# A change to a kernel

A Trainium2 kernel in raw Bass. Each change is traced through the code before it is run; then its result is given, and at the end why.

## The inputs

The reference program's inputs, by name, type and shape:

~~~text
L0_attn_x: float32 [8, 512, 128]
L0_attn_w_qkv: float32 [128, 384]
L0_attn_w_out: float32 [128, 128]
L0_attn_b_out: float32 [128]
L0_attn_mask_logits: float32 [5]
L0_ffn_Wr: float32 [8, 128]
L0_ffn_br: float32 [8]
L0_ffn_W1: float32 [8, 512, 128]
L0_ffn_b1: float32 [8, 512]
L0_ffn_W2: float32 [8, 128, 512]
L0_ffn_b2: float32 [8, 128]
L0_ffn_gamma: float32 [128]
L0_ffn_beta: float32 [128]
~~~

## The kernel

This version passes the check below. Parts that the changes do not touch are left out, as marked.

~~~python
from contextlib import ExitStack
import numpy as np
import concourse.bass as bass
from concourse import mybir
from concourse.alu_op_type import AluOpType as ALU
ACT = mybir.ActivationFunctionType
F32 = mybir.dt.float32
F32R = mybir.dt.float32r
BF16 = mybir.dt.bfloat16
I32 = mybir.dt.int32
U32 = mybir.dt.uint32
X = mybir.AxisListType.X
NB = 8
SCALE = 1.0 / np.sqrt(8.0)
EPS = 1e-5
MAGIC = 0x5F3759DF
HS = 32
STEPS = HS * NB
LAG = 15
T_XIN, T_Q, T_K, T_FIRST, T_HALF, T_V, T_MX = -40, -36, -34, -25, 4, 13, 11
T_PV = LAG + 3
T_OE = T_PV + 7
T_OL, T_REC, T_RB, T_XB = T_OE + 26, T_OE + 30, T_OE + 32, T_OE + 33
T_NORM, T_OUT, T_LN, T_NEWT = 60, 64, 66, 68
T_X1, T_ROUTE, T_GAP, T_W, T_ONE = 71, 73, 74, 76, 76
T_RANK = 78
T_TABLE = T_RANK + 3
T_FILL, SPARE_AT = 10, (121, 153)
GROUPS = ((0, 6), (6, 8))
TR, RP = 256, 2
TILES = [(2 * 512 * (hi - lo) + 8 * (TR - 1)) // TR for lo, hi in GROUPS]
SPARE = [n - 2 * 512 * (hi - lo) // TR for n, (lo, hi) in zip(TILES, GROUPS)]
REGION = [512 * (hi - lo) for lo, hi in GROUPS]
ALL_TILES = sum(TILES)
UNITS = 2 * ALL_TILES
PLAIN = 2 * TILES[0]
GROUP_OF = [0] * 6 + [1] * 2
SENDS = [(HS * b + 80, 1 if b in (5, 7) else 2) for b in range(NB)]
T_B = STEPS + 2
D_Y = 3
Y_FREE = -(-(STEPS + T_PV + 1 - T_B - D_Y) // 2)
T_XT, T_LOAD, T_WLOAD, T_YE, T_ZT = -3, -9, -4, 2 + D_Y, 3 + D_Y
C_AT = [T_B + 2 * (TILES[0] - 1) + T_ZT + 4 + 5 * k for k in range(6)]
C_AT += [max(C_AT[5] + 14, T_B + 2 * (ALL_TILES - 1) + T_ZT + 2) + 3 * k for k in range(2)]
C_STAGES = ("load", "sum", "sd0", "rs0", "norm0", "res", "sd1", "rs1", "norm1", "store")
C_APART = [dict(zip(C_STAGES, at)) for at in ((0, 8, 9, 10, 11, 12, 13, 14, 16, 17), (0, 1, 1, None, None, 2, 3, 3, 4, 5))]
G_END = C_AT[7] + 6
XB, WB, ZB = 4, 5, 3
class Once:
    def __init__(self, engine):
        self.engine, self.passed = engine, {}
    def wait_ge(self, sem, n):
        if n > self.passed.get(id(sem), 0):
            self.engine.wait_ge(sem, n)
            self.passed[id(sem)] = n
def batch_at(G, offset):
    b, rest = divmod(G - offset, HS)
    return b if rest == 0 and 0 <= b < NB else None
def group_at(G, offset):
    n, rest = divmod(G - offset, 8)
    return n if rest == 0 and 0 <= n < 4 * NB else None
def tile_at(G, offset):
    i, rest = divmod(G - T_B - offset, 2)
    return i if rest == 0 and 0 <= i < ALL_TILES else None
def step_at(G, offset):
    u = G - offset
    return u if 0 <= u < STEPS else None
TICKS = range(T_XIN, G_END)
def ring_order():
    uses = []
    for G in TICKS:
        u = step_at(G, LAG)
        if u is not None:
            uses += [("t", 2 * u), ("t", 2 * u + 1)]
        for name, at in (("q", T_Q), ("k", T_K), ("v", T_V)):
            if batch_at(G, at) is not None:
                uses.append((name, batch_at(G, at)))
        if group_at(G, T_MX) is not None:
            uses.append(("mx", group_at(G, T_MX)))
        for half in range(2):
            if batch_at(G, T_OUT + half) is not None:
                uses.append(("out", 2 * batch_at(G, T_OUT + half) + half))
        if batch_at(G, T_RANK) is not None:
            uses.append(("rank", batch_at(G, T_RANK)))
        if tile_at(G, T_XT) is not None:
            uses.append(("x", tile_at(G, T_XT)))
        if tile_at(G, T_ZT) is not None:
            uses.append(("z", tile_at(G, T_ZT)))
    return uses
def final_at(G, stage):
    return [b for b in range(NB) if C_APART[b // 6][stage] is not None and G == C_AT[b] + C_APART[b // 6][stage]]
USES = ring_order()
PLACE = {use: n for n, use in enumerate(USES)}
def build_program(nc, x, xT, wqkvT, wv, w_outT, b_out, mlog, wrT, br, w1T, w2T, biasT, gamma, beta,
                  basis, center, ident_c, tri_c, base_c, table_c, betaT, out):
    with ExitStack() as ctx:
        def sb(name, shape, dt=F32):
            return ctx.enter_context(nc.sbuf_tensor(name, shape, dt))
        def psum(name, shape):
            return ctx.enter_context(nc.psum_tensor(name, shape, F32))
        def sem(name):
            return ctx.enter_context(nc.semaphore(name))
        def sems(name, n):
            return [sem(f"{name}{i}") for i in range(n)]
        def dram(name, shape, dt=F32):
            return nc.dram_tensor(name, shape, dt, kind="Internal").ap()
        pe, act, dve, pool, sp = nc.tensor, nc.scalar, nc.vector, nc.gpsimd, nc.sync
        d_first, d_v, d_out_w, d_rest, d_id = (sem(f"d_{n}") for n in ("first", "v", "out_w", "rest", "id"))
        d_raw, d_ws, d_plain, d_bias = sems("d_raw", 2), sem("d_ws"), sem("d_plain"), sem("d_bias")
        d_x = sems("d_x", 4)
        d_qw, d_q0, d_q1, d_ow, d_ol, d_dl, d_rw, d_rl = (
            sems(f"d_{n}", 2) for n in ("qw", "q0", "q1", "ow", "ol", "dl", "rw", "rl"))
        d_fill, d_fb, d_send = sem("d_fill"), sems("d_fb", 4), sems("d_send", 2)
        d_w, d_xb, d_yd = sems("d_w", WB), sems("d_xb", XB), sems("d_yd", ZB)
        d_yc, d_fin = sems("d_yc", 12), sems("d_fin", 4)
        s_ones, s_eps, s_idr, s_tri, s_zero, s_sig, s_cm, s_fold, s_set, s_whi, s_wlo = (
            sem(f"s_{n}") for n in ("ones", "eps", "idr", "tri", "zero", "sig", "cm", "fold", "set", "whi", "wlo"))
        s_clear = sems("s_clear", 2)
        p_qk, p_v, p_mx, p_out, p_rank, p_x, p_z = (
            sem(f"p_{n}") for n in ("qk", "v", "mx", "out", "rank", "x", "z"))
        s_s, s_max, s_t, s_exp, s_pv, s_oe = (sem(f"s_{n}") for n in ("s", "max", "t", "exp", "pv", "oe"))
# ... lines 122 to 124 left out
        s_bn, s_mv, s_rs, s_x1, s_lg, s_top, s_idx, s_idf, s_one, s_gap, s_gexp, s_den, s_wa = (
            sem(f"s_{n}") for n in ("bn", "mv", "rs", "x1", "lg", "top", "idx", "idf", "one", "gap",
                                    "gexp", "den", "wa"))
        s_oh, s_pos, s_base, s_tab, s_nil = sem("s_oh"), sem("s_pos"), sem("s_base"), sem("s_tab"), sem("s_nil")
        s_xh, s_xl, s_b2, s_h, s_relu, s_hh, s_y, s_ye, s_z = (
            sem(f"s_{n}") for n in ("xh", "xl", "b2", "h", "relu", "hh", "y", "ye", "z"))
        s_hl = sem("s_hl")
        s_f, s_x1b, s_n0, s_cent, s_f2, s_fin = (sem(f"s_{n}") for n in ("f", "x1b", "n0", "cent", "f2", "fin"))
        s_cbn, s_cmv, s_sd, s_crs, s_nm = (sems(f"s_{n}", 2) for n in ("cbn", "cmv", "sd", "crs", "nm"))
        psS = [psum(f"psS{i}", [128, 2, 512]) for i in range(2)]
        psT = [psum(f"psT{i}", [128, 512]) for i in range(3)]
        psO = psum("psO", [128, 512])
        ident = sb("ident", [128, 128])
        CW = sb("CW", [128, 136])
# ... lines 139 to 145 left out
        ml = sb("ml", [128, 8])
        epsb = sb("epsb", [128, 1])
        tri, ones = sb("tri", [128, 128], BF16), sb("ones", [128, 128], BF16)
        bT = sb("bT", [128, 1])
        base0, base = sb("base0", [128, 2, 8]), sb("base", [128, 2, 8])
        TC = sb("TC", [128, 12 + 64 + 31 + 8])
        fill = sb("fill", [128, 512])
        QK = [sb(f"QK{i}", [128, 4, 2, 512], F32R) for i in range(2)]
        P = sb("P", [128, 12, 512])
        X1 = sb("X1", [128, 8, 4, 128])
        bias = sb("bias", [128, 8, 8])
        W = [sb(f"W{i}", [128, 2056], F32R) for i in range(WB)]
        BT = [[w[:, c:c + 5].bitcast(F32) for w in W] for c in (2048, 1024)]
        W1 = [[w[:, c:c + 1024] for w in W] for c in (1024, 0)]
        W2 = [w[:, 1032:1544].bitcast(F32) for w in W]
        rw = sb("rw", [128, 2, 1024])
        Vp = [sb(f"V{i}", [128, 1040]) for i in range(2)]
        V = [v[:, 0:1024].rearrange("p (t h d) -> p t h d", t=4, h=16) for v in Vp]
# ... lines 164 to 168 left out
        M = [sb(f"M{i}", [128, 4, 128], F32R) for i in range(2)]
        QT = [sb(f"QT{i}", [128, 512], F32R) for i in range(3)]
# ... lines 171 to 174 left out
        R = [sb(f"R{i}", [128, 4, 136]) for i in range(2)]
        wt, posi = sb("wt", [128, 8, 2, 4]), sb("posi", [128, 8, 2, 4], I32)
# ... lines 177 to 184 left out
        m01 = [sb(f"m01{i}", [128, 40], BF16) for i in range(2)]
        pos, sel = sb("pos", [128, 4, 8]), sb("sel", [128, 2, 4, 8])
        posf = sb("posf", [128, 8])
        nt_e, end_e = sb("nt_e", [128, 8]), sb("end_e", [128, 8])
        tcmp, tsum = sb("tcmp", [128, 31, 12]), sb("tsum", [128, 4, 31])
        tab = [sb(f"tab{i}", [128, 2, 31], I32) for i in range(2)]
        XT = [sb(f"XT{i}", [128, RP, 128]) for i in range(XB)]
        hL = [sb(f"hL{i}", [128, 512], F32R)[:] for i in range(4)]
        yT = [sb(f"yT{i}", [128, TR])[:] for i in range(2)]
        zt = [sb(f"zt{i}", [128, RP, 128]) for i in range(ZB)]
        cst = [sb(f"cst{i}", [128, 4, 6]) for i in range(2)]
        cmv = [sb(f"cmv{i}", [128, 4, 2]) for i in range(2)]
        csd, crs = ([sb(f"{n}{i}", [128, 4]) for i in range(2)] for n in ("csd", "crs"))
# ... lines 198 to 205 left out
        yc = [pf[:, 1024 * i:1024 * i + 1024].rearrange("p (c t d) -> p c t d", c=2, t=4) for i in range(3)]
        F = [pf[:, 3072 + 512 * i:3072 + 512 * i + 512].rearrange("p (t d) -> p t d", t=4) for i in range(4)]
        bs = Oe[:].rearrange("p a b -> p (a b)")
        wqk_t, cm = Oc[:, 0:256], Oc[:, 256:384]
        qk_dram = [dram(f"qk_dram{i}", (3, 128, 2, 512)) for i in range(2)]
        o_dram = [dram(f"o_dram{i}", (16, 32, 512)) for i in range(2)]
        r_dram = [dram(f"r_dram{i}", (16, 512)) for i in range(2)]
        ws = dram("ws", (8, 128, 2568))
        xs = [dram(f"xs{i}", (8 * REGION[i] + TR * SPARE[i], 128)) for i in range(2)]
        out_v = out.rearrange("b (t p) d -> b p t d", p=128)
        thr, lower, iota, iota8 = TC[:, 0:12], TC[:, 12:76], TC[:, 76:107], TC[:, 107:115]
        def rows(ap_row, n=128):
            return ap_row.partition_broadcast(n)
        def over(ap):
            return ap.unsqueeze(2).to_broadcast([128, 4, 8])
        def over_t(ap, n, t=4):
            return ap.unsqueeze(1).to_broadcast([128, t, n])
        freed_by = {"t": s_exp, "q": s_qc, "k": s_qc, "v": s_vs, "mx": s_qt, "out": s_r, "rank": s_base,
                    "x": s_xl, "z": s_z}
        def freed(use):
            name, n = use
            if name in "qk" and n == 0:
                return s_q0lo, 1 + (name == "k")
            count = {"q": 2 * n - 1, "k": 2 * n, "rank": n + 2}.get(name, n + 1)
            return freed_by[name], count
        def bank(name, n):
            return psT[PLACE[name, n] % 3]
        def head_v(b, kt, h):
            return Vp[b % 2][:, 256 * kt + 16 * h:256 * kt + 16 * h + 32]
        def h_bank(n):
            return (psS[0][:, 0, :], psS[0][:, 1, :], psS[1][:, 0, :])[n % 3]
        def y_bank(i):
            return psO[:, 0:TR] if i >= Y_FREE and (i - Y_FREE) % 2 == 0 else psS[1][:, 1, 0:TR]
        def sync_program():
            o = Once(sp)
            sp.dma_start(bs[:, 0:640], basis).then_inc(d_first, 16)
            sp.dma_start(wqk_t, wqkvT).then_inc(d_first, 16)
            sp.dma_start(ml[:, 0:5], rows(mlog)).then_inc(d_first, 16)
            sp.dma_start(xTs[0][:], xT[:, 0:512]).then_inc(d_x[0], 16)
            sp.dma_start(ident[:], ident_c).then_inc(d_id, 16)
            sp.dma_start(xTs[1][:], xT[:, 512:1024]).then_inc(d_x[1], 16)
            sp.dma_start(wvs[:], wv).then_inc(d_v, 16)
            sp.dma_start(CW[:, 0:128], center).then_inc(d_out_w, 16)
            sp.dma_start(wrs[:], wrT).then_inc(d_out_w, 16)
            sp.dma_start(woT[:], w_outT).then_inc(d_out_w, 16)
            sp.dma_start(bo[:], b_out).then_inc(d_out_w, 16)
            for e in range(2):
                sp.dma_start(rw[:, e, 0:512], w1T[:, 512 * e:512 * e + 512]).then_inc(d_raw[e], 16)
                sp.dma_start(rw[:, e, 512:1024], w2T[:, 512 * e:512 * e + 512]).then_inc(d_raw[e], 16)
            sp.dma_start(Dr[:, 0:128], tri_c).then_inc(d_rest, 16)
            sp.dma_start(brs[:], rows(br)).then_inc(d_rest, 16)
            sp.dma_start(bT[:], betaT).then_inc(d_rest, 16)
            sp.dma_start(base0[:].rearrange("p g e -> p (g e)"), rows(base_c)).then_inc(d_rest, 16)
            sp.dma_start(TC[:], rows(table_c)).then_inc(d_rest, 16)
            sp.dma_start(ga[:], rows(gamma)).then_inc(d_rest, 16)
            sp.dma_start(be[:], rows(beta)).then_inc(d_rest, 16)
            row, expert = [None] * ALL_TILES, [None] * ALL_TILES
            for G in TICKS:
                b = batch_at(G, T_XIN)
                if b is not None and b >= 2:
                    if b >= 4:
# ... lines 267 to 303 left out
                if (G - 14) % 16 == 0 and 0 <= e < 8:
                    o.wait_ge(s_wlo, 2 * e + 2)
                    sp.dma_start(ws[e][:, 0:2048], W[e % WB][:, 0:2048].bitcast(F32)).then_inc(d_ws, 16)
                    if e < 6:
                        o.wait_ge(d_plain, 16 * (e + 1))
# ... lines 309 to 313 left out
                    sp.dma_start(bias[:], biasT.rearrange("e p c -> p e c")).then_inc(d_bias, 16)
                if G == 58:
                    o.wait_ge(s_b2, 1)
                    sp.dma_start(ws[:, :, 2048:2056].rearrange("e p c -> p e c"), bias[:]).then_inc(d_bias, 16)
                if G in SPARE_AT:
                    i = SPARE_AT.index(G)
                    o.wait_ge(s_nil, 1)
                    sp.dma_start(xs[i][8 * REGION[i]:, :].rearrange("(s p r) c -> p s (r c)", p=128, r=RP),
                                 fill[:, 0:128 * RP].unsqueeze(1).to_broadcast([128, SPARE[i], 128 * RP])
                                 ).then_inc(d_fill, 16)
                b = batch_at(G, T_FILL)
                if b is not None:
                    o.wait_ge(s_nil, 1)
                    k = GROUP_OF[b]
                    r0 = 512 * (b - GROUPS[k][0])
                    dst = xs[k][0:8 * REGION[k], :].rearrange("(e w) c -> e w c", e=8)[:, r0:r0 + 512, :]
                    sp.dma_start(dst.rearrange("e (p r) c -> p e (r c)", r=4),
                                 fill[:].unsqueeze(1).to_broadcast([128, 8, 512])
                                 ).then_inc(d_fb[b % 4], 16)
                n = group_at(G, T_OE)
                if n is not None:
                    b, g = divmod(n, 4)
                    o.wait_ge(s_oe, n + 1)
                    if b >= 2 and g == 0:
# ... lines 338 to 354 left out
                if b is not None:
                    o.wait_ge(d_rw[b % 2], 16 * (b // 2 + 1))
                    o.wait_ge(s_tri, 1)
                    sp.dma_start(Dr[:], r_dram[b % 2].unsqueeze(1).to_broadcast([16, 8, 512])).then_inc(d_rl[b % 2], 16)
                i = tile_at(G, T_LOAD)
                if i is not None:
                    k = 0 if i < TILES[0] else 1
                    n = i - k * TILES[0]
                    if n == 0:
                        o.wait_ge(s_tab, 2 * (k + 1))
                        lo, hi = GROUPS[k]
                        for c in range(2):
                            o.wait_ge(d_send[c], 64 * hi)
                        o.wait_ge(d_fill, 32)
                        for b in range(lo, hi):
                            o.wait_ge(d_fb[b % 4], 16 * (b // 4 + 1))
                    if i == 0:
                        o.wait_ge(d_ws, 128)
                        o.wait_ge(d_bias, 32)
                    expert[i] = sp.value_load(tab[k][0:1, 0, n:n + 1], min_val=0, max_val=7)
                    row[i] = sp.value_load(tab[k][0:1, 1, n:n + 1], min_val=0, max_val=8 * REGION[k] + TR * SPARE[k] - TR)
                    if i >= XB:
                        o.wait_ge(p_x, i - XB + 1)
                    sp.dma_start(XT[i % XB][:].rearrange("p r c -> p (r c)"),
                                 xs[k][bass.ds(row[i], TR), :].rearrange("(p r) c -> p (r c)", r=RP)
                                 ).then_inc(d_xb[i % XB], 16)
                i = next((i for i in range(ALL_TILES) if G == T_B + 2 * i + (T_LOAD if i < WB else T_WLOAD)), None)
                if i is not None:
                    if i >= WB:
                        o.wait_ge(s_y, 2 * (i - WB) + 2)
                        o.wait_ge(s_ye, i - WB + 1)
                    if 2 * i < PLAIN:
                        sp.dma_start(W[i % WB][:].bitcast(F32),
                                     ws[bass.ds(expert[i], 1), :, 0:2056].rearrange("o p c -> p (o c)")).then_inc(d_w[i % WB], 16)
                    else:
                        o.wait_ge(d_plain, 128)
                        sp.dma_start(W[i % WB][:, 0:1544].bitcast(F32),
                                     ws[bass.ds(expert[i], 1), :, 1024:2568].rearrange("o p c -> p (o c)")).then_inc(d_w[i % WB], 16)
                i = tile_at(G, T_ZT + 1)
                if i is not None:
                    k = 0 if i < TILES[0] else 1
                    o.wait_ge(s_z, i + 1)
                    sp.dma_start(xs[k][bass.ds(row[i], TR), :].rearrange("(p r) c -> p (r c)", r=RP),
                                 zt[i % ZB][:].rearrange("p r c -> p (r c)")).then_inc(d_yd[i % ZB], 16)
                for b in final_at(G, "store"):
                    o.wait_ge(s_fin, 4 * (b + 1))
                    sp.dma_start(out_v[b], F[b % 4]).then_inc(d_fin[b % 4], 16)
            for i in range(4):
                o.wait_ge(d_fin[i], 16 * NB // 4)
        def tensor_program():
            o = Once(pe)
            def take(name, n):
                v = PLACE[name, n]
                if v >= 3:
                    o.wait_ge(*freed(USES[v - 3]))
                return psT[v % 3]
# ... lines 411 to 568 left out
        def scalar_program():
# ... lines 570 to 575 left out
            for G in TICKS:
# ... lines 577 to 635 left out
                if i is not None:
# ... lines 637 to 639 left out
                    else:
                        o.wait_ge(s_h, 2 * (i - 1))
                    act.copy(xh[i % 2], bank("x", i)[:, 0:TR]).then_inc(s_xh, 1)
                i = tile_at(G, T_YE)
                if i is not None:
                    o.wait_ge(s_y, 2 * i + 2)
                    if i >= 2:
                        o.wait_ge(p_z, i - 1)
                    act.activation(yT[i % 2], y_bank(i), ACT.Identity, bias=BT[2 * i >= PLAIN][i % WB][:, 4:5]).then_inc(s_ye, 1)
                n = G - T_B
                if 0 <= n < UNITS:
# ... lines 651 to 653 left out
                    elif n < PLAIN:
                        o.wait_ge(s_hl, n - 2)
                    elif n < PLAIN + 4:
                        o.wait_ge(s_hl, PLAIN)
                    else:
                        o.wait_ge(s_y, n - 3)
                    o.wait_ge(s_h, n + 1)
                    for m in range(2):
                        c = 2 * half + m
                        h = hF[n % 3] if n < PLAIN else hP[n % 4]
                        act.activation(h[:, TR * m:TR * m + TR], h_bank(n)[:, TR * m:TR * m + TR], ACT.Relu,
                                       bias=BT[n >= PLAIN][i % WB][:, c:c + 1]).then_inc(s_relu, 1)
                i = tile_at(G, T_ZT)
                if i is not None:
                    o.wait_ge(p_z, i + 1)
                    if i >= ZB:
                        o.wait_ge(d_yd[i % ZB], 16 * (i // ZB))
                    act.copy(zt[i % ZB][:].rearrange("p r c -> p (r c)"), bank("z", i)[:, 0:TR]).then_inc(s_z, 1)
                for b in final_at(G, "norm0"):
                    f = F[b % 4]
                    o.wait_ge(s_nm[0], b + 1)
                    for t in range(4):
                        act.activation(f[:, t, :], f[:, t, :], ACT.Identity, bias=cnm[0][:, t:t + 1],
# ... lines 677 to 688 left out
        def vector_program():
# ... lines 690 to 705 left out
            for G in TICKS:
# ... lines 707 to 778 left out
                if b is not None:
# ... lines 780 to 782 left out
                    dve.tensor_tensor(pos[:], bank("rank", b)[:, 0:32].rearrange("p (t e) -> p t e", t=4),
                                      over_t(base[:, k, :], 8), ALU.add).then_inc(s_pos, 1)
                    o.wait_ge(s_pos, 5 * b + 1)
                    dve.tensor_tensor(base[:, k, :], bank("rank", b)[:, 32:40], base[:, k, :], ALU.add).then_inc(s_base, 1)
                    dve.tensor_tensor(sel[:], oh[:], pos[:].unsqueeze(1).to_broadcast([128, 2, 4, 8]), ALU.mult
                                      ).then_inc(s_pos, 1)
                    o.wait_ge(s_pos, 5 * b + 2)
                    dve.tensor_reduce(posf[:], sel[:].rearrange("p c t e -> p (c t) e"), X, ALU.add).then_inc(s_pos, 1)
                    o.wait_ge(s_pos, 5 * b + 3)
                    dve.tensor_copy(posi[:, b].rearrange("p c t -> p (c t)"), posf[:]).then_inc(s_pos, 2)
                for k in range(2):
                    if G == HS * (GROUPS[k][1] - 1) + T_TABLE:
                        table(o, k)
                i = tile_at(G, T_XT)
                if i is not None:
                    o.wait_ge(s_xh, i + 1)
                    dve.tensor_tensor(xl[i % 2], bank("x", i)[:, 0:TR], xh[i % 2], ALU.subtract).then_inc(s_xl, 1)
                n = G - T_B
                if 0 <= n < PLAIN:
                    o.wait_ge(s_relu, 2 * n + 2)
                    if n >= 4:
                        o.wait_ge(s_y, n - 3)
                    dve.tensor_copy(hH[n % 4], hF[n % 3]).then_inc(s_hh, 1)
                    o.wait_ge(s_hh, n + 1)
                    dve.tensor_tensor(hL[n % 4], hF[n % 3], hH[n % 4], ALU.subtract).then_inc(s_hl, 1)
                for b in final_at(G, "sum"):
                    f, y = F[b % 4], yc[b % 3]
                    o.wait_ge(s_x1b, b + 1)
                    o.wait_ge(s_wa, 2 * b + 2)
                    if b >= 4:
                        o.wait_ge(d_fin[b % 4], 16 * (b // 4))
                    def first(t):
                        o.wait_ge(d_yc[4 * (b % 3) + t], 32 * (b // 3 + 1))
                        dve.scalar_tensor_tensor(out=f[:, t, :], in0=y[:, 0, t, :], scalar=wt[:, b, 0, t:t + 1],
                                                 in1=X1[:, b, t, :], op0=ALU.mult, op1=ALU.add).then_inc(s_f, 1)
                    def second(t, n):
                        o.wait_ge(s_f, 8 * b + n)
                        dve.scalar_tensor_tensor(out=f[:, t, :], in0=y[:, 1, t, :], scalar=wt[:, b, 1, t:t + 1],
                                                 in1=f[:, t, :], op0=ALU.mult, op1=ALU.add).then_inc(s_f, 1)
                    def stats(t, n):
                        o.wait_ge(s_f, 8 * b + n)
                        dve.bn_stats(cst[0][:, t, :], f[:, t, :]).then_inc(s_cbn[0], 1)
                    if b < 6:
# ... lines 826 to 852 left out
                for b in final_at(G, "res"):
                    f = F[b % 4]
                    if b < 6:
                        o.wait_ge(s_n0, 4 * b + 4)
                        dve.tensor_tensor(f, f, over_t(ga[:], 128), ALU.mult).then_inc(s_cent, 4)
                        o.wait_ge(s_cent, 4 * b + 4)
                        dve.tensor_tensor(f, f, X1[:, b], ALU.add).then_inc(s_f2, 4)
                    else:
                        o.wait_ge(s_sd[0], b + 1)
# ... lines 862 to 871 left out
                        for t in range(4):
                            o.wait_ge(s_cent, 4 * b + t + 1)
                            dve.scalar_tensor_tensor(out=f[:, t, :], in0=f[:, t, :], scalar=crs[0][:, t:t + 1],
                                                     in1=X1[:, b, t, :], op0=ALU.mult, op1=ALU.add).then_inc(s_f2, 1)
                    for t in range(4):
                        o.wait_ge(s_f2, 4 * b + t + 1)
# ... lines 878 to 884 left out
                for b in final_at(G, "rs1"):
# ... lines 886 to 890 left out
                    dve.scalar_tensor_tensor(out=cnm[1][:], in0=cmv[1][:, :, 0], scalar=-1.0, in1=crs[1][:],
                                             op0=ALU.mult, op1=ALU.mult).then_inc(s_nm[1], 1)
        def table(o, k):
            nt_k, region = TILES[k], REGION[k]
            most = region // TR
            lo, hi = GROUPS[k]
            before = (0, 11)[k]
            def done(n):
                o.wait_ge(s_tcount, before + n)
            cnt = tsum[:, 3, 0:8]
            o.wait_ge(s_base, 2 + hi - 1)
            dve.tensor_tensor(cnt, base[:, k, :], base0[:, k, :], ALU.subtract).then_inc(s_tcount, 1)
            done(1)
            dve.tensor_tensor(tcmp[:, 0:8, 0:most], cnt.unsqueeze(2).to_broadcast([128, 8, most]),
                              thr[:, 0:most].unsqueeze(1).to_broadcast([128, 8, most]), ALU.is_gt).then_inc(s_tcount, 1)
            done(2)
            dve.tensor_reduce(nt_e[:], tcmp[:, 0:8, 0:most], X, ALU.add).then_inc(s_tcount, 1)
            done(3)
            dve.tensor_tensor(tcmp[:, 0:8, 0:8], lower.rearrange("p (a b) -> p a b", a=8), over_t(nt_e[:], 8, 8),
                              ALU.mult).then_inc(s_tcount, 1)
            done(4)
            dve.tensor_reduce(end_e[:], tcmp[:, 0:8, 0:8], X, ALU.add).then_inc(s_tcount, 1)
            done(5)
            dve.tensor_tensor(tcmp[:, 0:nt_k, 0:8], iota[:, 0:nt_k].unsqueeze(2).to_broadcast([128, nt_k, 8]),
                              over_t(end_e[:], 8, nt_k), ALU.is_ge).then_inc(s_tcount, 1)
            done(6)
            dve.tensor_reduce(tsum[:, 0, 0:nt_k], tcmp[:, 0:nt_k, 0:8], X, ALU.add).then_inc(s_tcount, 1)
            done(7)
            dve.tensor_tensor(tcmp[:, 0:nt_k, 0:8], tcmp[:, 0:nt_k, 0:8], over_t(nt_e[:], 8, nt_k), ALU.mult
                              ).then_inc(s_tcount, 1)
            done(8)
            dve.tensor_reduce(tsum[:, 1, 0:nt_k], tcmp[:, 0:nt_k, 0:8], X, ALU.add).then_inc(s_tcount, 1)
            done(9)
            dve.tensor_scalar(tab[k][:, 0, 0:nt_k], tsum[:, 0, 0:nt_k], 7.0, None, ALU.min).then_inc(s_tab, 1)
            dve.tensor_tensor(tsum[:, 1, 0:nt_k], iota[:, 0:nt_k], tsum[:, 1, 0:nt_k], ALU.subtract).then_inc(s_tcount, 1)
            dve.tensor_scalar(tsum[:, 0, 0:nt_k], tsum[:, 0, 0:nt_k], float(region), None, ALU.mult).then_inc(s_tcount, 1)
            done(11)
            dve.scalar_tensor_tensor(out=tab[k][:, 1, 0:nt_k], in0=tsum[:, 1, 0:nt_k], scalar=float(TR),
                                     in1=tsum[:, 0, 0:nt_k], op0=ALU.mult, op1=ALU.add).then_inc(s_tab, 1)
        s_tcount = sem("s_tcount")
        def gpsimd_program():
            o = Once(pool)
            newton_done = 0
            for i in range(2):
                pool.memset(M[i][:].bitcast(F32), 0.0).then_inc(s_ones, 1)
            for i in range(2):
                pool.memset(QK[1][:, :, i, :].bitcast(F32), float(i)).then_inc(s_clear[1], 1)
            for i in range(2):
                pool.memset(Vp[i][:], 1.0).then_inc(s_ones, 1)
            pool.memset(ones[:], 1.0).then_inc(s_ones, 1)
            for i in range(2):
                pool.memset(m01[i][:], 0.0).then_inc(s_ones, 1)
            pool.memset(fill[:], 0.0).then_inc(s_nil, 1)
            for G in TICKS:
                n = group_at(G, T_MX - 2)
                if n is not None:
                    m = M[n % 2][:].rearrange("q t (j r) -> q t j r", j=4)
                    neg = mx[n % 3][:].rearrange("q (t j) -> q t j", t=4)
                    o.wait_ge(s_max, 8 * n + 8)
                    if n >= 2:
                        o.wait_ge(p_mx, n - 1)
                    pool.tensor_copy(m[:, :, :, 24], neg).then_inc(s_mhi, 1)
                    o.wait_ge(s_mhi, n + 1)
                    pool.tensor_tensor(m[:, :, :, 25], neg, m[:, :, :, 24], ALU.subtract).then_inc(s_mlo, 1)
                if G == 40:
                    o.wait_ge(d_bias, 16)
                    pool.tensor_tensor(bias[:, :, 4], bias[:, :, 4], bT[:].to_broadcast([128, 8]), ALU.subtract
                                       ).then_inc(s_b2, 1)
                if G == T_Q:
                    o.wait_ge(d_rest, 112)
                    pool.tensor_copy(base[:], base0[:]).then_inc(s_base, 1)
                    pool.tensor_copy(tri[:], Dr[:, 0:128]).then_inc(s_tri, 1)
                for w, at in ((0, T_Q + 1), (1, T_K + 1)):
                    b = batch_at(G, at)
                    if b:
                        o.wait_ge(s_qc, 2 * b + w - 1)
                        o.wait_ge(d_qw[(b - 1) % 2], 96 * ((b - 1) // 2 + 1))
                        pool.tensor_copy(qhi[:, w, :], qf[:, w, :]).then_inc(s_qhi, 1)
                        o.wait_ge(s_qhi, 2 * b + w - 1)
                        pool.tensor_tensor(qlo[:, w, :], qf[:, w, :], qhi[:, w, :], ALU.subtract).then_inc(s_ksp, 1)
                e, k = divmod((G - 3) // 8, 2)
                if (G - 3) % 8 == 0 and 0 <= e < 8:
                    o.wait_ge(d_raw[e % 2], 32 * (e // 2 + 1))
                    if e >= WB:
                        o.wait_ge(d_ws, 16 * (e - WB + 1))
                    raw, hi = rw[:, e % 2, 512 * k:512 * k + 512], W[e % WB][:, 1024 - 1024 * k:1536 - 1024 * k]
                    pool.tensor_copy(hi, raw).then_inc(s_whi, 1)
                    o.wait_ge(s_whi, 2 * e + k + 1)
                    pool.tensor_tensor(W[e % WB][:, 1536 - 1024 * k:2048 - 1024 * k], raw, hi, ALU.subtract
                                       ).then_inc(s_wlo, 1)
                b = batch_at(G, T_XB)
                if b is not None:
                    o.wait_ge(d_out_w, 64)
                    o.wait_ge(d_x[b % 4], 16 * (b // 4 + 1))
                    if b:
                        o.wait_ge(p_out, 2 * b)
                    pool.tensor_scalar(xTb[:], xTs[b % 4][:], bo[:, 0:1], None, ALU.add).then_inc(s_xtb, 1)
                b = batch_at(G, T_NORM)
                if b is not None:
# ... lines 990 to 992 left out
                    if b:
                        o.wait_ge(p_out, 2 * b)
                    pool.tensor_tensor(On[:], Oc[:], Dr[:], ALU.mult).then_inc(s_on, 1)
                b = next((batch_at(G, T_NEWT + k) for k in range(3) if batch_at(G, T_NEWT + k) is not None), None)
                if b is not None:
                    if batch_at(G, T_NEWT) is not None:
                        newton_done = 15 * b + 3
                    o.wait_ge(s_rs, newton_done)
                    pool.tensor_tensor(nt[:], rs[:], rs[:], ALU.mult).then_inc(s_rs, 1)
                    o.wait_ge(s_rs, newton_done + 1)
                    pool.tensor_tensor(nt[:], nt[:], ve[:], ALU.mult).then_inc(s_rs, 1)
                    o.wait_ge(s_rs, newton_done + 2)
                    pool.tensor_scalar(nt[:], nt[:], -0.5, 1.5, ALU.mult, ALU.add).then_inc(s_rs, 1)
                    o.wait_ge(s_rs, newton_done + 3)
                    pool.tensor_tensor(rs[:], rs[:], nt[:], ALU.mult).then_inc(s_rs, 1)
                    newton_done += 4
                b = batch_at(G, T_X1)
                if b is not None:
                    o.wait_ge(s_rs, 15 * b + 15)
                    if b:
                        o.wait_ge(s_idx, 4 * b)
                    pool.tensor_tensor(lg[:], R[b % 2][:, :, 128:136], over(rs[:]), ALU.mult).then_inc(s_lg, 1)
                    o.wait_ge(s_lg, 2 * b + 1)
                    pool.tensor_tensor(lg[:], lg[:], over_t(brs[:], 8), ALU.add).then_inc(s_lg, 1)
                    pool.tensor_tensor(X1[:, b], R[b % 2][:, :, 0:128],
                                       rs[:].unsqueeze(2).to_broadcast([128, 4, 128]), ALU.mult).then_inc(s_x1, 1)
                b = batch_at(G, T_ONE)
                if b is not None:
# ... lines 1021 to 1026 left out
                for b in range(NB):
                    n, rest = divmod(G - SENDS[b][0], SENDS[b][1])
                    if rest == 0 and 0 <= n < 8:
                        k = GROUP_OF[b]
                        o.wait_ge(s_pos, 5 * b + 5)
                        o.wait_ge(s_x1, b + 1)
                        o.wait_ge(d_fb[b % 4], 16 * (b // 4 + 1))
                        q, c = divmod(n, 2)
                        pool.indirect_dma_start(
                            xs[k], bass.IndirectOffsetOnAxis(posi[:, b, c, q:q + 1], 0),
                            X1[:, b, q, :], None).then_inc(d_send[b % 2], 16)
                b = next((b for b in range(NB) if G == SENDS[b][0] + 7 * SENDS[b][1] + 3), None)
                if b is not None:
                    o.wait_ge(d_rest, 112)
                    o.wait_ge(d_send[b % 2], 128 * (b // 2 + 1))
                    pool.tensor_tensor(X1[:, b], X1[:, b], over_t(be[:], 128), ALU.add).then_inc(s_x1b, 1)
                for b in range(NB):
                    t0 = G - C_AT[b]
                    some = range(t0, t0 + 1) if b < 6 else range(0, 4 if t0 == 0 else 0)
                    for t in some:
                        if not 0 <= t < 4:
                            continue
                        if t == 0:
                            last = TILES[0] if b < 6 else ALL_TILES
                            for k in range(ZB):
                                o.wait_ge(d_yd[k], 16 * len([i for i in range(last) if i % ZB == k]))
                            if b >= 3:
                                o.wait_ge(s_f, 8 * (b - 2))
                        for c in range(2):
                            pool.indirect_dma_start(
                                yc[b % 3][:, c, t, :], None, xs[GROUP_OF[b]],
                                bass.IndirectOffsetOnAxis(posi[:, b, c, t:t + 1], 0)).then_inc(d_yc[4 * (b % 3) + t], 16)
        sync_program()
        tensor_program()
        scalar_program()
        vector_program()
        gpsimd_program()
def _constants():
    n = np.arange(8)
    k = (n[:, None] - n[None, :]) % 8
    basis = np.zeros((128, 5, 128), np.float32)
# ... lines 1068 to 1075 left out
    p = np.arange(128)
    base = np.array([[REGION[g] * e for e in range(8)] for g in range(2)], np.float32)
    lower = (n[None, :] <= n[:, None]).astype(np.float32)
    table = np.concatenate([1.0 * TR * np.arange(12), lower.reshape(-1), np.arange(31.0), 1.0 * n]).astype(np.float32)
    center = (np.eye(128) - 1.0 / 128).astype(np.float32)
    tri = (p[:, None] < p[None, :]).astype(np.float32)
    return {"basis": basis.reshape(128, 640), "center": center, "ident_c": np.eye(128, dtype=np.float32),
            "tri_c": tri, "base_c": base.reshape(16), "table_c": table}
def kernel(**inputs):
    import concourse.bacc as bacc
    from concourse.bass_utils import run_bass_kernel_spmd
    a = {k: np.asarray(v) for k, v in inputs.items()}
    x = a["L0_attn_x"]
    wqkv = a["L0_attn_w_qkv"]
    W1, W2, b1 = a["L0_ffn_W1"], a["L0_ffn_W2"], a["L0_ffn_b1"]
    const = _constants()
    arrays = {
        "x": x,
        "xT": x.reshape(4096, 128).T,
        "wqkvT": np.concatenate([wqkv[:, 0:128].T, wqkv[:, 128:256].T], axis=1),
        "wv": wqkv[:, 256:384],
        "w_outT": a["L0_attn_w_out"].T,
        "b_out": a["L0_attn_b_out"].reshape(128, 1),
        "mlog": a["L0_attn_mask_logits"],
        "wrT": a["L0_ffn_Wr"].T,
        "br": a["L0_ffn_br"],
        "w1T": W1.reshape(4096, 128).T,
        "w2T": W2.transpose(0, 2, 1).reshape(32, 128, 128).transpose(1, 0, 2).reshape(128, 4096),
        "biasT": np.concatenate([b1.reshape(8, 4, 128).transpose(0, 2, 1), a["L0_ffn_b2"][:, :, None],
                                 np.zeros((8, 128, 3), np.float32)], axis=2),
        "gamma": a["L0_ffn_gamma"],
        "beta": a["L0_ffn_beta"],
        **const,
        "betaT": a["L0_ffn_beta"].reshape(128, 1),
    }
    arrays = {f"in_{k}": np.ascontiguousarray(v) for k, v in arrays.items()}
    nc = bacc.Bacc("TRN2", target_bir_lowering=False, num_devices=1)
    args = [nc.dram_tensor(n, v.shape, mybir.dt.from_np(v.dtype), kind="ExternalInput").ap() for n, v in arrays.items()]
    args.append(nc.dram_tensor("out_dram", (8, 512, 128), F32, kind="ExternalOutput").ap())
    build_program(nc, *args)
    r = run_bass_kernel_spmd(nc, [arrays], core_ids=[0])
    return r.results[0]["out_dram"]
~~~

## The check

Each version is built for the chip and then run in the instruction-level simulator with its race detector on. The run must end, and the outputs must be finite and agree with the reference within bounds. A version can fail by a data race, a semaphore race, a deadlock, NaN or inf, wrong values, a read of memory that it has not written, or a refusal by the build. The simulator fills memory that was never written with NaN and refuses most reads of bytes that still belong to an earlier tile.

## Change 1, to the kernel above

~~~diff
--- before.py
+++ after.py
@@ -45,7 +45,8 @@
 C_STAGES = ("load", "sum", "sd0", "rs0", "norm0", "res", "sd1", "rs1", "norm1", "store")
 C_APART = [dict(zip(C_STAGES, at)) for at in ((0, 8, 9, 10, 11, 12, 13, 14, 16, 17), (0, 1, 1, None, None, 2, 3, 3, 4, 5))]
 G_END = C_AT[7] + 6
-XB, WB, ZB = 4, 5, 3
+XB, WB, ZB, SB = 4, 5, 3, 8
+ROW, SINK = 132, 512
 class Once:
     def __init__(self, engine):
         self.engine, self.passed = engine, {}
@@ -92,7 +93,7 @@
 USES = ring_order()
 PLACE = {use: n for n, use in enumerate(USES)}
 def build_program(nc, x, xT, wqkvT, wv, w_outT, b_out, mlog, wrT, br, w1T, w2T, biasT, gamma, beta,
-                  basis, center, ident_c, tri_c, base_c, table_c, betaT, out):
+                  basis, center, ident_c, tri_c, base_c, table_c, sink_c, dest_c, betaT, out):
     with ExitStack() as ctx:
         def sb(name, shape, dt=F32):
             return ctx.enter_context(nc.sbuf_tensor(name, shape, dt))
@@ -112,7 +113,7 @@
             sems(f"d_{n}", 2) for n in ("qw", "q0", "q1", "ow", "ol", "dl", "rw", "rl"))
         d_fill, d_fb, d_send = sem("d_fill"), sems("d_fb", 4), sems("d_send", 2)
         d_w, d_xb, d_yd = sems("d_w", WB), sems("d_xb", XB), sems("d_yd", ZB)
-        d_yc, d_fin = sems("d_yc", 12), sems("d_fin", 4)
+        d_yc, d_fin, d_ids = sems("d_yc", 3), sems("d_fin", 4), sem("d_ids")
         s_ones, s_eps, s_idr, s_tri, s_zero, s_sig, s_cm, s_fold, s_set, s_whi, s_wlo = (
             sem(f"s_{n}") for n in ("ones", "eps", "idr", "tri", "zero", "sig", "cm", "fold", "set", "whi", "wlo"))
         s_clear = sems("s_clear", 2)
@@ -128,7 +129,7 @@
         s_oh, s_pos, s_base, s_tab, s_nil = sem("s_oh"), sem("s_pos"), sem("s_base"), sem("s_tab"), sem("s_nil")
         s_xh, s_xl, s_b2, s_h, s_relu, s_hh, s_y, s_ye, s_z = (
             sem(f"s_{n}") for n in ("xh", "xl", "b2", "h", "relu", "hh", "y", "ye", "z"))
-        s_hl = sem("s_hl")
+        s_hl, s_si, s_dest = sem("s_hl"), sem("s_si"), sem("s_dest")
         s_f, s_x1b, s_n0, s_cent, s_f2, s_fin = (sem(f"s_{n}") for n in ("f", "x1b", "n0", "cent", "f2", "fin"))
         s_cbn, s_cmv, s_sd, s_crs, s_nm = (sems(f"s_{n}", 2) for n in ("cbn", "cmv", "sd", "crs", "nm"))
         psS = [psum(f"psS{i}", [128, 2, 512]) for i in range(2)]
@@ -149,10 +150,12 @@
         bT = sb("bT", [128, 1])
         base0, base = sb("base0", [128, 2, 8]), sb("base", [128, 2, 8])
         TC = sb("TC", [128, 12 + 64 + 31 + 8])
-        fill = sb("fill", [128, 512])
+        fill = sb("fill", [128, 4 * ROW])
+        sink, dest = sb("sink", [128, 4], I32), sb("dest", [128, 2, 8, 4], I32)
         QK = [sb(f"QK{i}", [128, 4, 2, 512], F32R) for i in range(2)]
         P = sb("P", [128, 12, 512])
-        X1 = sb("X1", [128, 8, 4, 128])
+        X1e = sb("X1e", [128, 8, 4, ROW])
+        X1, X1d = X1e[:, :, :, 0:128], X1e[:].bitcast(I32)[:, :, :, 128]
         bias = sb("bias", [128, 8, 8])
         W = [sb(f"W{i}", [128, 2056], F32R) for i in range(WB)]
         BT = [[w[:, c:c + 5].bitcast(F32) for w in W] for c in (2048, 1024)]
@@ -188,7 +191,8 @@
         nt_e, end_e = sb("nt_e", [128, 8]), sb("end_e", [128, 8])
         tcmp, tsum = sb("tcmp", [128, 31, 12]), sb("tsum", [128, 4, 31])
         tab = [sb(f"tab{i}", [128, 2, 31], I32) for i in range(2)]
-        XT = [sb(f"XT{i}", [128, RP, 128]) for i in range(XB)]
+        XT = [sb(f"XT{i}", [128, RP, ROW]) for i in range(XB)]
+        si = [sb(f"si{i}", [128, RP], I32) for i in range(SB)]
         hL = [sb(f"hL{i}", [128, 512], F32R)[:] for i in range(4)]
         yT = [sb(f"yT{i}", [128, TR])[:] for i in range(2)]
         zt = [sb(f"zt{i}", [128, RP, 128]) for i in range(ZB)]
@@ -211,7 +215,8 @@
         o_dram = [dram(f"o_dram{i}", (16, 32, 512)) for i in range(2)]
         r_dram = [dram(f"r_dram{i}", (16, 512)) for i in range(2)]
         ws = dram("ws", (8, 128, 2568))
-        xs = [dram(f"xs{i}", (8 * REGION[i] + TR * SPARE[i], 128)) for i in range(2)]
+        xs = [dram(f"xs{i}", (8 * REGION[i] + TR * SPARE[i], ROW)) for i in range(2)]
+        yt = [dram(f"yt{i}", (SINK + 2 * REGION[i], 128)) for i in range(2)]
         out_v = out.rearrange("b (t p) d -> b p t d", p=128)
         thr, lower, iota, iota8 = TC[:, 0:12], TC[:, 12:76], TC[:, 76:107], TC[:, 107:115]
         def rows(ap_row, n=128):
@@ -257,6 +262,8 @@
             sp.dma_start(bT[:], betaT).then_inc(d_rest, 16)
             sp.dma_start(base0[:].rearrange("p g e -> p (g e)"), rows(base_c)).then_inc(d_rest, 16)
             sp.dma_start(TC[:], rows(table_c)).then_inc(d_rest, 16)
+            sp.dma_start(sink[:], sink_c).then_inc(d_ids, 16)
+            sp.dma_start(dest[:].rearrange("p c b t -> p (c b t)"), dest_c).then_inc(d_ids, 16)
             sp.dma_start(ga[:], rows(gamma)).then_inc(d_rest, 16)
             sp.dma_start(be[:], rows(beta)).then_inc(d_rest, 16)
             row, expert = [None] * ALL_TILES, [None] * ALL_TILES
@@ -317,18 +324,18 @@
                     sp.dma_start(ws[:, :, 2048:2056].rearrange("e p c -> p e c"), bias[:]).then_inc(d_bias, 16)
                 if G in SPARE_AT:
                     i = SPARE_AT.index(G)
-                    o.wait_ge(s_nil, 1)
+                    o.wait_ge(s_nil, 3)
                     sp.dma_start(xs[i][8 * REGION[i]:, :].rearrange("(s p r) c -> p s (r c)", p=128, r=RP),
-                                 fill[:, 0:128 * RP].unsqueeze(1).to_broadcast([128, SPARE[i], 128 * RP])
+                                 fill[:, 0:ROW * RP].unsqueeze(1).to_broadcast([128, SPARE[i], ROW * RP])
                                  ).then_inc(d_fill, 16)
                 b = batch_at(G, T_FILL)
                 if b is not None:
-                    o.wait_ge(s_nil, 1)
+                    o.wait_ge(s_nil, 3)
                     k = GROUP_OF[b]
                     r0 = 512 * (b - GROUPS[k][0])
                     dst = xs[k][0:8 * REGION[k], :].rearrange("(e w) c -> e w c", e=8)[:, r0:r0 + 512, :]
                     sp.dma_start(dst.rearrange("e (p r) c -> p e (r c)", r=4),
-                                 fill[:].unsqueeze(1).to_broadcast([128, 8, 512])
+                                 fill[:].unsqueeze(1).to_broadcast([128, 8, 4 * ROW])
                                  ).then_inc(d_fb[b % 4], 16)
                 n = group_at(G, T_OE)
                 if n is not None:
@@ -375,6 +382,7 @@
                     row[i] = sp.value_load(tab[k][0:1, 1, n:n + 1], min_val=0, max_val=8 * REGION[k] + TR * SPARE[k] - TR)
                     if i >= XB:
                         o.wait_ge(p_x, i - XB + 1)
+                        o.wait_ge(s_si, i - XB + 1)
                     sp.dma_start(XT[i % XB][:].rearrange("p r c -> p (r c)"),
                                  xs[k][bass.ds(row[i], TR), :].rearrange("(p r) c -> p (r c)", r=RP)
                                  ).then_inc(d_xb[i % XB], 16)
@@ -390,12 +398,16 @@
                         o.wait_ge(d_plain, 128)
                         sp.dma_start(W[i % WB][:, 0:1544].bitcast(F32),
                                      ws[bass.ds(expert[i], 1), :, 1024:2568].rearrange("o p c -> p (o c)")).then_inc(d_w[i % WB], 16)
-                i = tile_at(G, T_ZT + 1)
-                if i is not None:
-                    k = 0 if i < TILES[0] else 1
-                    o.wait_ge(s_z, i + 1)
-                    sp.dma_start(xs[k][bass.ds(row[i], TR), :].rearrange("(p r) c -> p (r c)", r=RP),
-                                 zt[i % ZB][:].rearrange("p r c -> p (r c)")).then_inc(d_yd[i % ZB], 16)
+                for b in final_at(G, "load"):
+                    k = GROUP_OF[b]
+                    first = 0 if k == 0 else TILES[0]
+                    for z in range(ZB):
+                        o.wait_ge(d_yd[z], 32 * len([i for i in range(first + TILES[k]) if i % ZB == z]))
+                    if b >= 3:
+                        o.wait_ge(s_f, 8 * (b - 2))
+                    r0 = SINK + 1024 * (b - GROUPS[k][0])
+                    sp.dma_start(yc[b % 3].rearrange("p c t d -> p (c t d)"),
+                                 yt[k][r0:r0 + 1024, :].rearrange("(p r) d -> p (r d)", p=128)).then_inc(d_yc[b % 3], 16)
                 for b in final_at(G, "store"):
                     o.wait_ge(s_fin, 4 * (b + 1))
                     sp.dma_start(out_v[b], F[b % 4]).then_inc(d_fin[b % 4], 16)
@@ -667,7 +679,7 @@
                 if i is not None:
                     o.wait_ge(p_z, i + 1)
                     if i >= ZB:
-                        o.wait_ge(d_yd[i % ZB], 16 * (i // ZB))
+                        o.wait_ge(d_yd[i % ZB], 32 * (i // ZB))
                     act.copy(zt[i % ZB][:].rearrange("p r c -> p (r c)"), bank("z", i)[:, 0:TR]).then_inc(s_z, 1)
                 for b in final_at(G, "norm0"):
                     f = F[b % 4]
@@ -795,6 +807,10 @@
                         table(o, k)
                 i = tile_at(G, T_XT)
                 if i is not None:
+                    o.wait_ge(d_xb[i % XB], 16 * (i // XB + 1))
+                    if i >= SB:
+                        o.wait_ge(d_yd[(i - SB) % ZB], 32 * ((i - SB) // ZB + 1))
+                    dve.tensor_copy(si[i % SB][:], XT[i % XB][:].bitcast(I32)[:, :, 128]).then_inc(s_si, 1)
                     o.wait_ge(s_xh, i + 1)
                     dve.tensor_tensor(xl[i % 2], bank("x", i)[:, 0:TR], xh[i % 2], ALU.subtract).then_inc(s_xl, 1)
                 n = G - T_B
@@ -812,7 +828,7 @@
                     if b >= 4:
                         o.wait_ge(d_fin[b % 4], 16 * (b // 4))
                     def first(t):
-                        o.wait_ge(d_yc[4 * (b % 3) + t], 32 * (b // 3 + 1))
+                        o.wait_ge(d_yc[b % 3], 16 * (b // 3 + 1))
                         dve.scalar_tensor_tensor(out=f[:, t, :], in0=y[:, 0, t, :], scalar=wt[:, b, 0, t:t + 1],
                                                  in1=X1[:, b, t, :], op0=ALU.mult, op1=ALU.add).then_inc(s_f, 1)
                     def second(t, n):
@@ -941,6 +957,10 @@
             for i in range(2):
                 pool.memset(m01[i][:], 0.0).then_inc(s_ones, 1)
             pool.memset(fill[:], 0.0).then_inc(s_nil, 1)
+            pool.memset(X1e[:, :, :, 128:ROW], 0.0).then_inc(s_nil, 1)
+            o.wait_ge(s_nil, 2)
+            o.wait_ge(d_ids, 32)
+            pool.tensor_copy(fill[:].bitcast(I32).rearrange("p (r c) -> p r c", r=4)[:, :, 128], sink[:]).then_inc(s_nil, 1)
             for G in TICKS:
                 n = group_at(G, T_MX - 2)
                 if n is not None:
@@ -1031,31 +1051,30 @@
                         o.wait_ge(s_pos, 5 * b + 5)
                         o.wait_ge(s_x1, b + 1)
                         o.wait_ge(d_fb[b % 4], 16 * (b // 4 + 1))
-                        q, c = divmod(n, 2)
+                        c, q = divmod(n, 4)
+                        if q == 0:
+                            if c:
+                                o.wait_ge(d_send[b % 2], 128 * (b // 2) + 64)
+                            pool.tensor_copy(X1d[:, b], dest[:, c, b, :]).then_inc(s_dest, 1)
+                        o.wait_ge(s_dest, 2 * b + c + 1)
                         pool.indirect_dma_start(
                             xs[k], bass.IndirectOffsetOnAxis(posi[:, b, c, q:q + 1], 0),
-                            X1[:, b, q, :], None).then_inc(d_send[b % 2], 16)
+                            X1e[:, b, q, :], None).then_inc(d_send[b % 2], 16)
                 b = next((b for b in range(NB) if G == SENDS[b][0] + 7 * SENDS[b][1] + 3), None)
                 if b is not None:
                     o.wait_ge(d_rest, 112)
                     o.wait_ge(d_send[b % 2], 128 * (b // 2 + 1))
                     pool.tensor_tensor(X1[:, b], X1[:, b], over_t(be[:], 128), ALU.add).then_inc(s_x1b, 1)
-                for b in range(NB):
-                    t0 = G - C_AT[b]
-                    some = range(t0, t0 + 1) if b < 6 else range(0, 4 if t0 == 0 else 0)
-                    for t in some:
-                        if not 0 <= t < 4:
-                            continue
-                        if t == 0:
-                            last = TILES[0] if b < 6 else ALL_TILES
-                            for k in range(ZB):
-                                o.wait_ge(d_yd[k], 16 * len([i for i in range(last) if i % ZB == k]))
-                            if b >= 3:
-                                o.wait_ge(s_f, 8 * (b - 2))
-                        for c in range(2):
-                            pool.indirect_dma_start(
-                                yc[b % 3][:, c, t, :], None, xs[GROUP_OF[b]],
-                                bass.IndirectOffsetOnAxis(posi[:, b, c, t:t + 1], 0)).then_inc(d_yc[4 * (b % 3) + t], 16)
+                i = tile_at(G, T_ZT + 1)
+                if i is not None:
+                    o.wait_ge(s_z, i + 1)
+                    o.wait_ge(s_si, i + 1)
+                    if i:
+                        o.wait_ge(d_yd[(i - 1) % ZB], 32 * ((i - 1) // ZB + 1))
+                    for r in range(RP):
+                        pool.indirect_dma_start(
+                            yt[0 if i < TILES[0] else 1], bass.IndirectOffsetOnAxis(si[i % SB][:, r:r + 1], 0),
+                            zt[i % ZB][:, r, :], None).then_inc(d_yd[i % ZB], 16)
         sync_program()
         tensor_program()
         scalar_program()
@@ -1079,8 +1098,12 @@
     table = np.concatenate([1.0 * TR * np.arange(12), lower.reshape(-1), np.arange(31.0), 1.0 * n]).astype(np.float32)
     center = (np.eye(128) - 1.0 / 128).astype(np.float32)
     tri = (p[:, None] < p[None, :]).astype(np.float32)
+    own = np.array([b - GROUPS[GROUP_OF[b]][0] for b in range(NB)])
+    dest = (SINK + 8 * p[:, None, None, None] + 4 * np.arange(2)[:, None, None] + 1024 * own[:, None] + np.arange(4)
+            ).astype(np.int32)
     return {"basis": basis.reshape(128, 640), "center": center, "ident_c": np.eye(128, dtype=np.float32),
-            "tri_c": tri, "base_c": base.reshape(16), "table_c": table}
+            "tri_c": tri, "base_c": base.reshape(16), "table_c": table,
+            "sink_c": np.arange(SINK, dtype=np.int32).reshape(128, 4), "dest_c": dest.reshape(128, 64)}
 def kernel(**inputs):
     import concourse.bacc as bacc
     from concourse.bass_utils import run_bass_kernel_spmd
~~~

### Trace

1. The hunks, in order.
 - Constants: SB=8, ROW=132, SINK=512.
 - Signature: `sink_c, dest_c` before `betaT`.
 - Semaphores: `d_yc` shrinks from 12 to 3; `d_ids`, `s_si`, `s_dest` are new.
 - SBUF: `fill` becomes [128, 528]; `sink`, `dest`, `si[8]` are new; `X1` becomes a view of `X1e` (132-wide rows) and `X1d` its int32 column 128; `XT` rows become 132 wide.
 - DRAM: `xs` rows become 132 wide; `yt` has SINK + 2*REGION rows.
 - SP: loads `sink` and `dest`; fills wait for `s_nil` 3; tile loads also wait for `s_si`; the tile store is replaced by a plain per-batch load of `yc` from `yt`.
 - ACT: the `zt` reuse wait goes from 16 to 32 per tile.
 - DVE: copies column 128 of `XT` into `si`; `first` waits on `d_yc[b % 3]`.
 - Pool: set-up of `fill` and `X1e`; sends go c by c with an id copy; gathers are removed and tile scatters added.
 - Host: `sink_c`, `dest_c`.

2. Argument order. `arrays` expands `**const` ending in table_c, sink_c, dest_c, then betaT. The signature reads `table_c, sink_c, dest_c, betaT, out`. They match.

3. Id layout. `dest` is SINK + 8p + 4c + 1024*own + t, broadcast to (128, 2, 8, 4), matching `dest[128,2,8,4]` and "p c b t". The reader takes r0 = SINK + 1024*own and "(p r) d" with r = 8, into "p (c t d)". Row r is 4c + t on both sides. For b=5 the last id is 512 + 5120 + 1023 = 6655, and `yt[0]` has 512 + 6144 = 6656 rows. For b=7 the last is 512 + 1024 + 1023 = 2559 of 2560. In bounds.

4. Set-up bytes. Does the id write into `fill` race with its memset, or meet an unloaded `sink`? Two memsets raise `s_nil` to 2, Pool waits `s_nil` 2 and `d_ids` 32 (two DMAs of 16), and the copy raises it to 3. SP fills wait for 3. `X1e[:, :, :, 128:ROW]` is zeroed and waited for before any id copy, so columns 129..131 are written when a send reads all 132. SP issues the two id loads ahead of its tick loop without a wait, so Pool cannot block there.

5. Repeated scatter indices. The Trainium skill says that destination indices must be unique within one indirect DMA. A 512-row fill has id 4p + r, which is the row modulo 512; tiles are 256 rows, aligned, so their sink ids differ. A spare tile has 4p and 4p+1, also distinct. Token ids start at 512 and are unique. Different tiles do reuse sink rows, but `o.wait_ge(d_yd[(i - 1) % ZB], 32 * ((i - 1) // ZB + 1))` finishes tile i-1 first. The two scatters r=0 and r=1 of one tile hit different rows.

6. Sends. Batch 0 starts at G=80, step 2: c=0 for n=0..3, c=1 for n=4..7. Before the id column is overwritten for c=1, `d_send[b % 2]` must reach 128*(b//2) + 64. Earlier batches of that parity were awaited in full at the `s_x1b` step (97 for b=0, and b=2 starts at 144), and only four sends of this batch are issued, so 64 means all four. `s_dest` is 2b + c + 1: 1 and 2 for b=0, 15 and 16 for b=7. Batches do not interleave. The later `d_send` target of 128*(b//2+1) is unchanged.

7. Data types. The id copy on Pool is int32 to int32 with values below 6656, exact even through fp32. The DMA moves raw bytes. `si` is read by DVE through an int32 view, shape [128, 2]. These operands are SBUF with four-byte alignment, legal for both engines.

8. `XT` and `si` reuse. Tile i's load at 258+2i-9 waits `s_si` i-3, produced for tile i-4 at 258+2i-11. Tile 4 waits for 1, tile 45 for 42. DVE waits `d_xb[i % XB]` before its read. For `si`, tile 8 waits `d_yd[0]` at 32, meaning tile 0's two scatters; tile 45 waits tile 37, z=1, at 32*13 = 416, and tiles 1, 4, ..., 37 are 13. Pool waits `s_si` i+1 before using the offsets.

9. `zt` reuse. ACT for tile 3 waits `d_yd[0]` 32, for tile 45 `d_yd[0]` 480; tiles 0..42 with z=0 number 15. Could a later tile's increment meet the wait? The chain in step 5 issues tile i only after i-1 is complete, so it cannot.

10. Removed SP store. It carried the wait on `s_z`; Pool now has `o.wait_ge(s_z, i + 1)`. Weight reuse keeps its explicit `s_y` and `s_ye` waits, and tile inputs keep `p_x`. The removed Pool gathers carried the `d_yd` and `s_f` waits; both reappear in the SP "load" block.

11. `yc` loads. TILES are 31 and 15. At G=328, b=0 waits 32*11, 32*10, 32*10; tile 30 is scattered at 325. Group 1 starts at 367, after tile 45 at 355, and waits for 46 tiles. Every (token, c) id of the group has been scattered by then, so no row of `yt` is read unwritten. `yc` lies in `pf`, whose definition is left out; the ordering after attention still runs through `d_yd` and `s_z` as before. Slot reuse: b=3 waits `s_f` 8, b=7 waits `s_f` 40. `d_yc[b % 3]` receives 16 per batch and `first` waits 16*(b//3+1): b=7 gives 48 on semaphore 1, from b=1, 4, 7.

12. Is there a cycle? Pool at 2i+7 (after T_B) waits ACT at 2i+6. ACT there waits the Pool scatter of 2(i-3)+7 = 2i+1. DVE at 2i-3 waits the scatter of 2(i-8)+7 = 2i-9, and the load at 2i-9. SP at 328 waits Pool at 325. Group 1's first load at 311 waits sends ending at 311, and nothing in those Pool ticks waits for tile 31. Every edge goes to an earlier tick, or to the same tick without a return edge.

13. Shape changes felt elsewhere. `X1[:, b]` and `X1[:, b, t, :]` still give 128 columns. `XT` has no such view: its row is now 132 wide, and TensorE's read of it is left out. A slice of 0:128 there would stay legal, a bare `:` would not; the printed lines do not decide this. SBUF growth is about 1 KiB per partition, and the total cannot be formed.

14. Weighing. No race, stale count, unwritten row or cycle emerged. The riskiest new access is the scatter into shared sink rows, closed by the wait on tile i-1's `d_yd`. The remaining doubt is the unseen TensorE read of the wider `XT`, which would make a build refusal. The forecast is a pass.

Verdict before the run: it passes the check (chance of passing: 72 in 100).

### Result

The version passed the check. It also gave the right result on a Trainium2 chip.

## Why change 1 passed

A near version failed with a data race:

~~~text
RaceCondition: Single-core race (core 0)
WRITE(yt0) without proper synchronization with prior op WRITE(yt0) that updates d_yd0 to 304, but this WRITE only waited on d_yd0 >= 288. Both are SDMA packets (numbered per (queue, engine) ring, over the whole run, in the order their producers registered them): prior is packet #118 on SWDGE queue 0 (qPoolDynamic) engine 1; current is packet #120 on SWDGE queue 0 (qPoolDynamic) engine 8: different SDMA engines of one queue, and nothing but a waited semaphore orders packets across engines. Remedy: wait the earlier DMA's semaphore before issuing the later one, or keep every packet of one destina [cut]
[cut]
~~~

From that version to this one:

~~~diff
--- before.py
+++ after.py
@@ -1070,4 +1070,6 @@
                     o.wait_ge(s_z, i + 1)
                     o.wait_ge(s_si, i + 1)
+                    if i:
+                        o.wait_ge(d_yd[(i - 1) % ZB], 32 * ((i - 1) // ZB + 1))
                     for r in range(RP):
                         pool.indirect_dma_start(
~~~

All 46 tiles send their filler rows to the same sink rows 0..511 of `yt[0]` or `yt[1]`. Two tiles of one group can therefore write the same DRAM row. Both scatters run from the Pool queue, and the Trainium skill's DMA page states that nothing orders DMAs across the 16 engines; only a waited completion semaphore does. The line that keeps it right is `o.wait_ge(d_yd[(i - 1) % ZB], 32 * ((i - 1) // ZB + 1))`: tile i issues only after both scatters of tile i-1 have landed, so by induction after all earlier ones.

The near version lacks just that wait, and the message names the gap. `d_yd0` at 304 is 32*9 + 16, the first scatter of tile 27. The 288 that was waited on is the ACT wait `32 * (i // ZB)` for tile 27, met through `s_z`; it covers tiles 0 to 24 of that slot. The later write is likely tile 28's first scatter. The 64 sends come before, so with one packet per DMA in each ring, counted from 0, tile 27 starts at #118 and tile 28 at #120. `s_z` and `s_si` order the data that a scatter reads; through ACT's reuse wait `s_z` also covers the scatters up to tile i-3, but not those of tiles i-1 and i-2 to the same rows.

The trace in hindsight. Step 5 decided it: it saw that tiles share sink rows and closed that with the wait on tile i-1, which is the line missing from the near version. No step's conclusion is false; step 7 only misnames a buffer, since DVE writes `si` and what it reads through the int32 view is `XT`. The recounts hold: 31 and 15 tiles, 32*13 = 416 for tile 37, 480 for tile 45, loads at 328 and 367, SBUF growth of 1040 bytes per partition in tensor sizes alone. Step 13 rested on left-out lines, TensorE's read of the wider `XT`, and step 11 on the left-out `pf`; the pass settles both doubts for the build and the simulator, and the correct result on the chip agrees.

To carry over. When plain stores become indirect scatters that share dump rows, check that each scatter waits for the completion semaphore of earlier scatters to those rows; waits that protect only the source buffers need not order the destination.
